# Causal rotary attention and routed expert products added to the input

A Trainium2 kernel in raw Bass, and a series of changes to it. Each change is traced through the code, then its result is given.

The kernel normalises 512-token batches, projects them to queries, keys and values, and runs causal attention over 16 heads taken in 8 pairs, one pair per unit. Tokens are also scattered to tiles sorted by expert, multiplied by that expert's weights and gathered back, and both results are added to the input. PE does all products and transposes, with float32r operands split into high and low parts. ACT copies and exponentiates, DVE forms the low parts and reductions, Pool builds masks and moves rows by index, and SP issues plain DMAs. Scores live in `ps_s`, everything else rotates through the four `ps_g` banks in the order of `uses`; named semaphores and PE's `until` list order the engines.

## The inputs

The reference program's inputs, by name, type and shape:

~~~text
L0_attn_x: float32 [16, 512, 256]
L0_attn_wqkv: float32 [3072, 256]
L0_attn_wo: float32 [256, 1024]
L0_attn_q_norm_w: float32 [64]
L0_attn_k_norm_w: float32 [64]
L0_ffn_gate_w: float32 [8, 256]
L0_ffn_expert_w: float32 [8, 256, 256]
~~~

## The kernel

This version passes the check below. Parts that the changes do not touch are left out, as marked.

~~~python
from contextlib import ExitStack
from functools import lru_cache
import numpy as np
import concourse.bass as bass
from concourse import mybir
from concourse.alu_op_type import AluOpType as ALU
ACT = mybir.ActivationFunctionType
AX = mybir.AxisListType
F32 = mybir.dt.float32
F32R = mybir.dt.float32r
BF16 = mybir.dt.bfloat16
U32 = mybir.dt.uint32
I32 = mybir.dt.int32
P = 128
HEADS = 16
D = 64
HEADS_OF_PAIR = 2
PAIRS = HEADS // HEADS_OF_PAIR
SCALE = D ** -0.5
RMS_EPS = 1e-6
LN_EPS = 1e-5
MASKED = -1e30
TERMS = ((0, 0), (0, 1), (1, 0))
ITEMS = (1, 3, 2, 0)
BANKS = 4
GROUP = 2
DEPTH = 3
LAST = (1, 1, 1, 2, 2, 2, 3, 3, 3, 4, 4, 4, 5, 5, 5)
STATS_PAIR = 4
NORM_PAIR = 5
XT_PAIR = 6
START_PAIR = 1
CHOOSE_PAIR = 7
class Seen:
    def __init__(self, eng):
        self.eng, self.n = eng, {}
    def __call__(self, sem, by=1):
        self.n[sem] = self.n.get(sem, 0) + by
        return self.n[sem]
def block_program(nc, x, wqkv_t, wo_t, norm_w, rope_cos, rope_sin, expert_t, out):
    B, T, C = x.shape
    NT = T // P
    NC = C // P
    E = expert_t.shape[2]
    PW = 2 * D
    U = B * PAIRS
    G = B // GROUP
    GT = GROUP * NT
    NS = GT + E - 1
    assert PW == P and E == PAIRS and C == 2 * P and T == 512 and B % GROUP == 0 and GROUP == 2
    x_rows = x.rearrange("b (t p) c -> b p t c", p=P)
    out_rows = out.rearrange("b (t p) c -> b p t c", p=P)
    with ExitStack() as ctx:
        def sb(name, shape, dt=F32):
            return ctx.enter_context(nc.sbuf_tensor(name, shape, dt))
        def sem(name):
            return ctx.enter_context(nc.semaphore(name))
        w_qkv = sb("w_qkv", [P, 2, NC, E + PAIRS * 3 * PW], F32R)
        w_out = sb("w_out", [P, 2, PAIRS, C], F32R)
        t_cos = sb("t_cos", [P, NT, 2, D])
        t_sin = sb("t_sin", [P, NT, 2, D])
        nw = sb("nw", [P, 2, D])
        ident = sb("ident", [P, P])
        ident_b = sb("ident_b", [P, P], BF16)
        mask_b = sb("mask_b", [P, P], BF16)
        ident_x = sb("ident_x", [P, P], BF16)
        mask_x = sb("mask_x", [P, P], BF16)
        counts_i = sb("counts_i", [P, NS], I32)
        tile_no = sb("tile_no", [P, NS])
        thresholds = sb("thresholds", [P, GT])
        tri_b = sb("tri_b", [P, P], BF16)
        ones_b = sb("ones_b", [P, P], BF16)
        before = sb("before", [P, E, E])
        neg_half = sb("neg_half", [P, 2, 4])
        xin = sb("xin", [P, NT, C])
        xn = sb("xn", [P, GROUP, NT, C])
        acc = sb("acc", [P, 4, NT, C])
        xn_t = sb("xn_t", [P, 2, NC, T], F32R)
        ln_stat = sb("ln_stat", [P, NT, 6])
        ln_mv = sb("ln_mv", [P, NT, 2])
        ln_ve = sb("ln_ve", [P, NT])
        ln_rstd = sb("ln_rstd", [P, NT])
        top = sb("top", [P, NT, 8])
        top_i = sb("top_i", [P, NT, 8], U32)
        chosen = sb("chosen", [P, NT])
# ... lines 86 to 120 left out
        w_dram = nc.dram_tensor("w_dram", [E, P, 2, NC, C], F32).ap()
        x_dram = [nc.dram_tensor(f"x_dram{n}", [NS * P, C], F32).ap() for n in range(2)]
        y_dram = [nc.dram_tensor(f"y_dram{n}", [NS * P, C], F32).ap() for n in range(2)]
        ps_s = [ctx.enter_context(nc.psum_tensor(f"ps_s{i}", [P, 2, 512], F32)) for i in range(2)]
        ps_g = [ctx.enter_context(nc.psum_tensor(f"ps_g{i}", [P, 512], F32)) for i in range(BANKS)]
# ... lines 126 to 129 left out
        s_iota_dve = sem("s_iota_dve")
        s_pool_self = sem("s_pool_self")
        s_dve_self = sem("s_dve_self")
        s_masks_pe = sem("s_masks_pe")
# ... lines 134 to 194 left out
        def live(u):
            return 0 <= u < U
        def pair_of(u):
            return u % PAIRS
        def batch_of(u):
            return u // PAIRS
        def gate_cols(u):
            return E if pair_of(u) == 0 else 0
        def tile(t):
            return slice(t * P, (t + 1) * P)
        def width(k):
            return (ITEMS[k] + 1) * P
        def turns_x(u):
            return pair_of(u) == XT_PAIR and 0 <= batch_of(u) and batch_of(u) + 1 < B
        def ranks_in(u):
            return batch_of(u) // GROUP if live(u) and u % (GROUP * PAIRS) == PAIRS - 1 else None
        def slots_in(u):
            return ranks_in(u - 1)
        @lru_cache(None)
        def sorted_tiles(u):
            found = []
            for g in range(G):
                for s in range(NS):
                    if u == (U - 6 + LAST[s] if g == G - 1 else min(U - 6, g * GROUP * PAIRS + 13 + s)):
                        found.append(g * NS + s)
            return tuple(found)
        def back_in(u):
            for b in range(B):
                g, half = divmod(b, GROUP)
                if u == (U + half if g == G - 1 else g * GROUP * PAIRS + 28 + 3 * half):
                    return b
            return None
        def added_in(u):
            for b in range(B):
                g, half = divmod(b, GROUP)
                if u == (U + 1 + half if g == G - 1 else min(U, g * GROUP * PAIRS + 30 + 3 * half)):
                    return b
            return None
        def projection(u):
            if not 3 <= u < U + 3:
                return None
            return divmod(u - 3, 2)
        def prob_at(k):
            return sum(width(n) for n in range(k))
        def narrow(k):
            return ITEMS[k] <= 1
        def pt_parts(k):
            return ((0, 2),) if narrow(k) else ((0, 1), (1, 2))
        def pt_count(u, k, part):
            return sum(len(pt_parts(n)) for n in range(NT)) * u + sum(len(pt_parts(n)) for n in range(k)) + part + 1
        @lru_cache(None)
        def uses(u):
            found = []
            tiles = sorted_tiles(u)
            if live(u - 1):
                found += ["pt2.0", "pt2.1", "pt3.0"]
            found += [f"xs{i}" for i in tiles[0:2]]
            if live(u + 1):
                found += ["qkv3"]
            found += [f"ex{i}" for i in tiles[0:1]] + [f"xs{i}" for i in tiles[2:3]]
            if live(u - 1):
                found += ["o"]
            found += [f"ex{i}" for i in tiles[1:3]]
            if turns_x(u):
                found += ["xt0", "xt1"]
            if projection(u):
                found += ["proj"]
            if live(u + 1):
                found += ["kt", "qt"]
            if live(u + 2):
                found += ["qkv0"]
            if live(u):
                found += ["pt0.0"]
            if live(u + 2):
                found += ["qkv1", "qkv2"]
            if ranks_in(u) is not None:
                found += ["rank"]
            if live(u):
                found += ["pt1.0", "pt1.1"]
            return tuple(found)
        @lru_cache(None)
        def uses_until(u):
            return NC if u < -1 else uses_until(u - 1) + len(uses(u - 1))
        def g_bank(u, use):
            return (uses_until(u) + uses(u).index(use)) % BANKS
        def qkv_bank(u, t):
            return g_bank(u - 1 if t >= 3 else u - 2, f"qkv{t}")
        def qk_bank(u, n):
            return g_bank(u - 1, ("kt", "qt")[n])
        def xt_bank(b, c):
            return g_bank((b - 1) * PAIRS + XT_PAIR, f"xt{c}") if b else c
        def row_parts(b):
            return (slice(0, 2), slice(2, NT)) if b == B - 1 else (slice(0, NT),)
        def scatters(u):
            for n in range(3):
                g = slots_in(u - 1 - n)
                if g is not None and g < G - 1:
                    return g, range(3 * n, min(3 * n + 3, GT))
            for n in range(2):
                g = slots_in(u - n)
                if g == G - 1:
                    return g, range(NT * n, NT * n + NT)
            return None
        def gathers(u):
            found = []
            for n in range(2):
                b = back_in(u - n)
                if b is not None and b < B - GROUP:
                    found.append((b, range(2 * n, 2 * n + 2)))
                elif b is not None and n == 0:
                    found.append((b, range(NT)))
            return found
        def gathered(b):
            return xn[:, b % GROUP, :, :] if b >= B - GROUP else y_back[:, :, :]
        def back_sem(b):
            return (s_y_last[b % GROUP], 16 * NT) if b >= B - GROUP else (s_y_back[b % 2], NT * loads(b))
        def loads(i, of=2):
            return 16 * (i // of + 1)
        staged = (prob_t[:, :, :, :].rearrange("p a t n -> p (a t n)"), prob[:, :, :].rearrange("p h n -> p (h n)"),
                  acc[:, 0:2, :, :].rearrange("p a t c -> p (a t c)"))
        def weight_chunks():
            stop = (0, E + 3 * PW, E + PAIRS * 3 * PW // 2, E + PAIRS * 3 * PW)
            places = ((0, 0), (0, stop[1]), (0, 2 * stop[1]), (0, stop[1] + stop[2]), (1, 0), (2, 0))
            for n, (to, at) in enumerate(places):
                c, first, last = n % NC, stop[n // NC], stop[n // NC + 1]
                yield w_qkv[:, :, c, first:last], wqkv_t[:, c, first:last], staged[to][:, at:at + last - first]
        wo_raw = acc[:, 2:4, :, :].rearrange("p a t (n c) -> p (a t n) c", c=C)
        we_raw = y_back[:, :, :].rearrange("p (n k) c -> p n k c", n=2)
        @block.sync
        def _(sp):
# ... lines 325 to 352 left out
            def store(i):
                g, s = divmod(i, NS)
                sp.wait_ge(s_ys, i + 1)
                sp.dma_start(y_dram[g % 2][s * P:(s + 1) * P, :], y_rows_s[:, i % 2, :]).then_inc(s_y_stored[i % 2], 16)
            def unit(u):
# ... lines 358 to 370 left out
                    store(i)
                    if i + DEPTH < G * NS:
                        fetch(i + DEPTH)
                b = added_in(u)
                if b is not None:
                    for n, rows in enumerate(row_parts(b)):
                        sp.wait_ge(s_y_added, b + 1 + n)
                        sp.dma_start(out_rows[b][:, rows, :], acc[:, b % 4, rows, :]).then_inc(s_out_stored[b % 2], 16)
            for u in units:
                unit(u)
            for n in range(2):
                sp.wait_ge(s_out_stored[n], 16 * (B // 2 + n))
        @block.gpsimd
        def _(pool):
            seen = Seen(pool)
            pool.memset(ident[:, :], 0.0)
            pool.memset(ident_b[:, :], 0.0)
            pool.memset(mask_b[:, :], 0.0)
            pool.memset(ident_x[:, :], 0.0)
            pool.memset(mask_x[:, :], 0.0)
            pool.memset(tri_b[:, :], 0.0)
            pool.memset(ones_b[:, :], 1.0)
            pool.memset(before[:, :, :], 0.0)
            pool.memset(onehot_b[:, GT * E:], 0.0)
            pool.memset(xn[:, 1, 0, :], 0.0).then_inc(s_x_zero, 1)
            pool.memset(neg_half[:, :, :], -0.5)
            pool.memset(qk_sq[:, :, :, D:D + 1], D * RMS_EPS)
            pool.iota(counts_i[:, :], [[1, NS]], base=0, channel_multiplier=0).then_inc(s_pool_self, 1)
            pool.wait_ge(s_pool_self, seen(s_pool_self))
            for m in (ident, ident_b):
                pool.affine_select(out=m[:, :], in_=m[:, :], compare_op=ALU.not_equal, fill=1.0,
                                   base=0, pattern=[[-1, P]], channel_multiplier=1)
            pool.affine_select(out=mask_b[:, :], in_=mask_b[:, :], compare_op=ALU.is_ge, fill=MASKED,
                               base=0, pattern=[[-1, P]], channel_multiplier=1)
            pool.affine_select(out=ident_x[:, 0:D], in_=ident_x[:, 0:D], compare_op=ALU.not_equal, fill=1.0,
                               base=-D, pattern=[[-1, D]], channel_multiplier=1)
            pool.affine_select(out=ident_x[:, D:P], in_=ident_x[:, D:P], compare_op=ALU.not_equal, fill=1.0,
                               base=0, pattern=[[-1, D]], channel_multiplier=1)
            pool.affine_select(out=mask_x[:, 0:D], in_=mask_x[:, 0:D], compare_op=ALU.is_ge, fill=MASKED,
                               base=-D, pattern=[[-1, D]], channel_multiplier=1)
            pool.affine_select(out=mask_x[:, D:P], in_=mask_x[:, D:P], compare_op=ALU.is_ge, fill=MASKED,
                               base=0, pattern=[[-1, D]], channel_multiplier=1).then_inc(s_pool_self, 1)
            pool.wait_ge(s_pool_self, seen(s_pool_self))
            pool.affine_select(out=mask_x[:, D:P], in_=mask_x[:, D:P], compare_op=ALU.is_ge, fill=MASKED,
                               base=D - 1, pattern=[[0, D]], channel_multiplier=-1)
            pool.affine_select(out=tri_b[:, :], in_=tri_b[:, :], compare_op=ALU.is_ge, fill=1.0,
                               base=0, pattern=[[-1, P]], channel_multiplier=1).then_inc(s_masks_pe, 1)
            pool.affine_select(out=before[:, :, :], in_=before[:, :, :], compare_op=ALU.is_ge, fill=1.0,
                               base=0, pattern=[[-1, E], [1, E]], channel_multiplier=0)
            pool.tensor_copy(tile_no[:, :], counts_i[:, :]).then_inc(s_iota_dve, 1)
            def row_deviations(b):
                pool.wait_ge(s_var_pool, b + 1)
                pool.tensor_tensor(ln_rstd[:, :], ln_ve[:, :], neg_half[:, 0, :], ALU.pow).then_inc(s_rstd_dve, 1)
            def rotate(u, t):
                cos, sin, rot = [y.rearrange("p (h two d) -> p h two d", two=2, d=D // 2)
                                 for y in (qk_cos[:, t % 2, :], qk_sin[:, t % 2, :], qk_rot[:, t, :])]
                pool.wait_ge(s_products, NT * u + t + 1)
                for a in range(2):
                    r = pool.tensor_tensor(rot[:, :, a, :], cos[:, :, a, :], sin[:, :, 1 - a, :], ALU.add)
                r.then_inc(s_rot, 1)
            def scale(u, ts):
                pool.wait_ge(s_sums, NT * u + ts[-1] + 1)
                pool.tensor_tensor(rms_inv[:, ts[0]:ts[-1] + 1, :], ss[:, ts[0]:ts[-1] + 1, :], neg_half[:, :, :],
                                   ALU.pow).then_inc(s_pool_self, 1)
                pool.wait_ge(s_pool_self, seen(s_pool_self))
                for t in ts:
                    rot = qk_rot[:, t, :].rearrange("p (n d) -> p n d", d=D)
                    r = pool.tensor_tensor(rot, rot, rms_inv[:, t, :].unsqueeze(2).to_broadcast([P, 4, D]), ALU.mult)
                return r
            def scatter_rows(g, ts):
                pool.wait_ge(s_slots, g + 1)
                if g == 0 and ts.start == 0:
                    pool.wait_ge(s_zeroed, 32)
                for t in ts:
                    pool.indirect_dma_start(x_dram[g % 2], bass.IndirectOffsetOnAxis(ap=slot_i[:, g % 2, t:t + 1], axis=0),
                                            xn[:, t // NT, t % NT, :], None).then_inc(s_scattered, 16)
            def gather_rows(b, ts):
                g, half = divmod(b, GROUP)
                for n in range(2):
                    pool.wait_ge(s_y_stored[n], 16 * ((NS * (g + 1) + 1 - n) // 2))
                if 1 <= b < B - GROUP:
                    pool.wait_ge(s_y_added, b)
                for t in ts:
                    at = slot_i[:, g % 2, half * NT + t:half * NT + t + 1]
                    pool.indirect_dma_start(gathered(b)[:, t, :], None, y_dram[g % 2],
                                            bass.IndirectOffsetOnAxis(ap=at, axis=0)).then_inc(back_sem(b)[0], 16)
            def unit(u):
                if live(u + 1):
# ... lines 459 to 475 left out
            for table in (t_cos, t_sin):
                r = pool.tensor_copy(table[:, :, 1, :], table[:, :, 0, :])
            r.then_inc(s_pool_self, 1)
            pool.wait_ge(s_pool_self, seen(s_pool_self))
            for table in (t_cos, t_sin):
                for t in range(NT):
# ... lines 482 to 486 left out
        def _(act):
            def take_xt(b):
                for c in range(NC):
                    act.wait_ge(s_xt, NC * b + c + 1)
                    act.activation(xn_t[:, 0, c, :], ps_g[xt_bank(b, c)][:, :], ACT.Copy).then_inc(s_xt_hi, 1)
            def take_qkv(u, t):
                gate = gate_cols(u)
                ps = ps_g[qkv_bank(u, t)][:, gate:]
                n = NT * u + t
                act.wait_ge(s_qkv, n + 1)
                if n >= 2:
                    act.wait_ge(s_sums, n - 1)
                act.activation(qk_sq[:, t % 2, :, 0:D], ps[:, 0:2 * PW].rearrange("p (n d) -> p n d", d=D), ACT.Square)
                if gate:
                    act.activation(scores_g[:, t, :], ps_g[qkv_bank(u, t)][:, 0:E], ACT.Copy).then_inc(s_gate, 1)
                act.activation(v[:, u % 3, t, :], ps[:, 2 * PW:3 * PW], ACT.Copy).then_inc(s_v, 1)
            def take_qk(u):
                for n, dst in enumerate((k_t, q_t)):
                    act.wait_ge(s_qk_t, 2 * u + n + 1)
                    act.activation(dst[:, 0, :], ps_g[qk_bank(u, n)][:, :], ACT.Copy).then_inc(s_qk_hi, 1)
            def softmax(u, k):
                i, w, n = ITEMS[k], width(k), NT * u + k
                act.wait_ge(s_max, n + 1)
                if n == 0:
                    act.wait_ge(s_w_free, 6)
                for h in range(HEADS_OF_PAIR):
                    r = act.activation(prob[:, h, prob_at(k):prob_at(k) + w], ps_s[n % 2][:, h, 0:w], ACT.Exp, bias=neg_max[:, i, h:h + 1],
                                       scale=1.0, accum_out=row_sum[:, u % 2, k, h:h + 1])
                    r.then_inc(s_prob, 1)
            def take_pt(u, k):
                i, w = ITEMS[k], width(k)
                if u == 0 and k == 0:
                    act.wait_ge(s_w_free, 4)
                for part, (h0, h1) in enumerate(pt_parts(k)):
                    act.wait_ge(s_pt, pt_count(u, k, part))
                    act.activation(prob_t[:, h0:h1, 0:i + 1, tile(i)],
                                   ps_g[g_bank(u + k // 2, f"pt{k}.{part}")][:, 0:(h1 - h0) * w].rearrange("p (h j q) -> p h j q",
                                                                                                 h=h1 - h0, q=P),
                                   ACT.Copy).then_inc(s_prob_t, 1)
            def scale_probs(u, k):
                n, w = NT * u + k, width(k)
                act.wait_ge(s_inv, 2 * u + k // 2 + 1)
                for h in range(HEADS_OF_PAIR):
                    r = act.activation(prob[:, h, prob_at(k):prob_at(k) + w], prob[:, h, prob_at(k):prob_at(k) + w], ACT.Copy, scale=sum_inv[:, k, h:h + 1])
                r.then_inc(s_narrow, 1)
            def split_weights(n):
                act.wait_ge(s_wo_loaded, 16)
                act.activation(w_out[:, 0, n, :], wo_raw[:, n, :], ACT.Copy)
                act.wait_ge(s_we_loaded[n % 2], loads(n))
                if n >= 2:
                    act.wait_ge(s_we_stored[n % 2], loads(n - 2))
                act.activation(w_tile[:, n % 2, 0, :, :], we_raw[:, n % 2, :, :], ACT.Copy).then_inc(s_split_hi, 1)
            def take_o(u):
                act.wait_ge(s_o, u + 1)
                act.activation(o_t[:, 0, u % 4, :], ps_g[g_bank(u + 1, "o")][:, :], ACT.Copy).then_inc(s_o_hi, 1)
            def take_xs(u, i):
                act.wait_ge(s_xs_t, i + 1)
                act.activation(x_cols_s[:, i % DEPTH, 0, :, :].rearrange("p c t -> p (c t)"), ps_g[g_bank(u, f"xs{i}")][:, 0:C],
                               ACT.Copy).then_inc(s_xs_hi, 1)
            def take_ys(u, i):
                act.wait_ge(s_expert, i + 1)
                if i >= 2:
                    act.wait_ge(s_y_stored[i % 2], loads(i - 2))
                act.activation(y_rows_s[:, i % 2, :], ps_g[g_bank(u, f"ex{i}")][:, 0:C], ACT.Copy).then_inc(s_ys, 1)
            def unit(u):
                tiles = sorted_tiles(u)
                if live(u - 1):
                    take_pt(u - 1, 2)
                    take_pt(u - 1, 3)
                for i in tiles[0:2]:
                    take_xs(u, i)
                if live(u + 1):
                    take_qkv(u + 1, 3)
                if live(u):
                    softmax(u, 0)
                    softmax(u, 1)
                if u == -1:
                    for n in range(2, 6):
                        high_weights(n)
                for i in tiles[0:1]:
                    take_ys(u, i)
                for i in tiles[2:3]:
                    take_xs(u, i)
                if live(u - 1):
                    take_o(u - 1)
                if live(u):
                    scale_probs(u, 0)
                if turns_x(u):
                    take_xt(batch_of(u) + 1)
                for i in tiles[1:3]:
                    take_ys(u, i)
                if 0 <= u < E:
                    split_weights(u)
                if live(u + 1):
                    take_qk(u + 1)
                if live(u):
                    softmax(u, 2)
                if live(u + 2):
                    take_qkv(u + 2, 0)
                if live(u):
                    take_pt(u, 0)
                if live(u + 2):
                    take_qkv(u + 2, 1)
# ... lines 590 to 596 left out
            def high_weights(n):
                dst, src, raw = tuple(weight_chunks())[n]
                act.wait_ge(w_loaded[n], 16)
                act.activation(dst[:, 0, :], raw, ACT.Copy).then_inc(s_w_hi, 1)
# ... lines 601 to 606 left out
        def _(pe):
            until = [() for _ in range(BANKS)]
            def bank(i, *released):
                for sem, n in until[i]:
                    pe.wait_ge(sem, n)
                until[i] = released
                return ps_g[i]
            def product(ps, lhs, rhs, parts):
                for c in parts:
                    for a, b in TERMS:
                        r = pe.matmul(ps, lhs(a, c), rhs(b, c), start=(c == parts[0] and (a, b) == TERMS[0]),
                                      stop=(c == parts[-1] and (a, b) == TERMS[-1]))
                return r
            def transpose_xn(b):
                pe.wait_ge(s_xn_pe, b + 1)
                for c in range(NC):
                    ps = bank(xt_bank(b, c), (s_xt_lo, NC * b + c + 1))
                    for t in range(NT):
                        r = pe.transpose(ps[:, tile(t)], xn[:, b % GROUP, t, tile(c)], ident[:, :])
                    r.then_inc(s_xt, 1)
            def qkv(u, t):
                b, gate = batch_of(u), gate_cols(u)
                at = E - gate + pair_of(u) * 3 * PW
                if pair_of(u) == 0 and t == 0:
                    pe.wait_ge(s_xt_lo, NC * (b + 1))
                if u in (1, PAIRS // 2) and t == 0:
                    pe.wait_ge(s_w_free, 4 if u == 1 else 6)
                n = NT * u + t
                product(bank(qkv_bank(u, t), (s_products, n + 1))[:, 0:gate + 3 * PW], lambda a, c: xn_t[:, a, c, tile(t)],
                        lambda w, c: w_qkv[:, w, c, at:at + gate + 3 * PW], range(NC)).then_inc(s_qkv, 1)
            def transpose_xs(u, i):
                pe.wait_ge(s_xs_loaded[i % DEPTH], loads(i, DEPTH))
                ps = bank(g_bank(u, f"xs{i}"), (s_xs_lo, i + 1))
                for c in range(NC):
                    r = pe.transpose(ps[:, tile(c)], x_rows_s[:, i % DEPTH, tile(c)], ident[:, :])
                r.then_inc(s_xs_t, 1)
            def expert(u, i):
                pe.wait_ge(s_xs_lo, i + 1)
                pe.wait_ge(s_w_tile[i % DEPTH], loads(i, DEPTH))
                product(bank(g_bank(u, f"ex{i}"), (s_ys, i + 1))[:, 0:C], lambda a, c: x_cols_s[:, i % DEPTH, a, c, :],
                        lambda w, c: w_tile[:, i % DEPTH, w, c, :], range(NC)).then_inc(s_expert, 1)
            def ranks(u):
                g, n = ranks_in(u), (GT + 1) * E
                pe.wait_ge(s_onehot, GROUP * (g + 1))
                ps = bank(g_bank(u, "rank"), (s_rank_taken, g + 1))
                pe.matmul(ps[:, 0:n], tri_b[:, :], onehot_b[:, :], start=True, stop=False, skip_group_check=True)
                for back in range(1, GT + 1):
                    r = pe.matmul(ps[:, back * E:n], ones_b[:, :], onehot_b[:, 0:n - back * E], start=False,
                                  stop=(back == GT), skip_group_check=True)
                r.then_inc(s_rank, 1)
            def project(u):
                group, half = projection(u)
                pe.wait_ge(s_o_lo, 2 * group + 2)
                pe.wait_ge(s_wo_split, pair_of(2 * group) + 2)
                ps = bank(g_bank(u, "proj"), (s_proj_added, u - 2))
                for t in (2 * half, 2 * half + 1):
                    r = product(ps[:, (t % 2) * C:(t % 2 + 1) * C], lambda a, n: o_t[:, a, (2 * group + n) % 4, tile(t)],
                                lambda w, n: w_out[:, w, pair_of(2 * group + n), :], range(2))
                r.then_inc(s_proj, 1)
            def transpose_qk(u):
                pe.wait_ge(s_scaled, u + 1)
                for n in range(2):
                    ps = bank(qk_bank(u, n), (s_qk_lo, 2 * u + n + 1))
                    for t in range(NT):
                        r = pe.transpose(ps[:, tile(t)], qk_rot[:, t, tile(1 - n)], ident[:, :])
                    r.then_inc(s_qk_t, 1)
            def scores(u, k0):
                n0 = NT * u + k0
                if k0 == 0:
                    pe.wait_ge(s_qk_lo, 2 * (u + 1))
                if n0 >= 2:
                    pe.wait_ge(s_prob, 2 * n0)
                for half in range(2):
                    for n in (n0, n0 + 1):
                        at = ITEMS[n - NT * u] * P
                        for h in range(HEADS_OF_PAIR):
                            ident_h, mask_h = (ident_b, mask_b) if h == half else (ident_x, mask_x)
                            rows = slice(h * D, (h + 1) * D)
                            pe.matmul(ps_s[n % 2][:, h, at + half * D:at + P], ident_h[rows, :], mask_h[rows, half * D:P],
                                      start=(half == 0), stop=False, skip_group_check=True)
                for n in (n0, n0 + 1):
                    i, w = ITEMS[n - NT * u], width(n - NT * u)
                    for m, (a, b) in enumerate(TERMS):
                        for h in range(HEADS_OF_PAIR):
                            rows = slice(h * D, (h + 1) * D)
                            r = pe.matmul(ps_s[n % 2][:, h, 0:w], q_t[rows, a, tile(i)], k_t[rows, b, 0:w],
                                          start=False, stop=(m == 2), skip_group_check=True)
                    r.then_inc(s_scores, 1)
            def transpose_probs(u, k):
                n = NT * u + k
                pe.wait_ge(s_narrow if narrow(k) else s_wide, 2 * u + k // 2 + 1)
                for part, (h0, h1) in enumerate(pt_parts(k)):
                    ps = bank(g_bank(u + k // 2, f"pt{k}.{part}"), (s_prob_t, pt_count(u, k, part)))
                    for h in range(h0, h1):
                        for j in range(ITEMS[k] + 1):
                            r = pe.transpose(ps[:, tile((h - h0) * (ITEMS[k] + 1) + j)], prob[:, h, prob_at(k) + j * P:prob_at(k) + (j + 1) * P], ident[:, :])
                    r.then_inc(s_pt, 1)
            def values(u):
                pe.wait_ge(s_prob_t, pt_count(u, NT - 1, 0))
                ps = bank(g_bank(u + 1, "o"), (s_o_lo, u + 1))
                for j in range(NT):
                    for h in range(HEADS_OF_PAIR):
                        rows = slice(h * D, (h + 1) * D)
                        r = pe.matmul(ps[rows, j * P:], v[:, u % 3, j, rows], prob_t[:, h, j, j * P:],
                                      start=(j == 0), stop=(j == NT - 1), skip_group_check=True)
                r.then_inc(s_o, 1)
            def unit(u):
                tiles = sorted_tiles(u)
                if live(u):
                    scores(u, 0)
                if live(u - 1):
                    transpose_probs(u - 1, 2)
                    transpose_probs(u - 1, 3)
                for i in tiles[0:2]:
                    transpose_xs(u, i)
                if live(u + 1):
                    qkv(u + 1, 3)
                for i in tiles[0:1]:
                    expert(u, i)
                for i in tiles[2:3]:
                    transpose_xs(u, i)
                if live(u - 1):
                    values(u - 1)
                if live(u):
                    scores(u, 2)
                for i in tiles[1:3]:
                    expert(u, i)
                if turns_x(u):
                    transpose_xn(batch_of(u) + 1)
                if projection(u):
                    project(u)
                if live(u + 1):
                    transpose_qk(u + 1)
                if live(u + 2):
                    qkv(u + 2, 0)
                if live(u):
                    transpose_probs(u, 0)
                if live(u + 2):
                    qkv(u + 2, 1)
                    qkv(u + 2, 2)
                if ranks_in(u) is not None:
                    ranks(u)
                if live(u):
                    transpose_probs(u, 1)
            pe.wait_ge(s_masks_pe, 1)
            transpose_xn(0)
            pe.wait_ge(s_w_free, 2)
            for u in units:
                unit(u)
        @block.vector
        def _(dve):
            seen = Seen(dve)
            def own(r):
                r.then_inc(s_dve_self, 1)
                dve.wait_ge(s_dve_self, seen(s_dve_self))
            def row_stats(b):
                if b >= 1:
                    dve.wait_ge(s_x_loaded, 16 * b)
                for t in range(NT):
                    r = dve.bn_stats(ln_stat[:, t, :], xin[:, t, :])
                own(r)
                for t in range(NT):
                    r = dve.bn_aggr(ln_mv[:, t, :], ln_stat[:, t, :])
                own(r)
                dve.tensor_scalar(ln_ve[:, :], ln_mv[:, :, 1], LN_EPS, None, ALU.add).then_inc(s_var_pool, 1)
            def normalise_x(b):
                dve.wait_ge(s_rstd_dve, b + 1)
                if b == 1:
                    dve.wait_ge(s_zeroed, 32)
                if b >= GROUP:
                    dve.wait_ge(s_scattered, 16 * GT * (b // GROUP))
                for t in range(NT):
                    r = dve.tensor_scalar(xn[:, b % GROUP, t, :], xin[:, t, :], ln_mv[:, t, 0:1], ln_rstd[:, t:t + 1],
                                          ALU.subtract, ALU.mult)
                r.then_inc(s_xn_pe, 1)
            def take_xt(b):
                for c in range(NC):
                    dve.wait_ge(s_xt_hi, NC * b + c + 1)
                    dve.tensor_tensor(xn_t[:, 1, c, :], ps_g[xt_bank(b, c)][:, :],
                                      xn_t[:, 0, c, :].bitcast(F32), ALU.subtract).then_inc(s_xt_lo, 1)
            def start_rows(b):
                if b >= 4:
                    dve.wait_ge(s_out_stored[b % 2], loads(b - 4))
                dve.tensor_tensor(acc[:, b % 4, :, :], xin[:, :, :], xn[:, b % GROUP, :, :], ALU.add).then_inc(s_x_free, 1)
            def choose(b):
# ... lines 792 to 798 left out
                own(dve.tensor_copy(chosen[:, :], top_i[:, :, 0]))
                at = b % GROUP * NT
                for t in range(NT):
                    r = dve.tensor_scalar(onehot[:, at + t, :], tile_no[:, 0:E], chosen[:, t:t + 1], None, ALU.is_equal)
# ... lines 803 to 805 left out
            def take_rank(u):
                g = ranks_in(u)
                dve.wait_ge(s_rank, g + 1)
                dve.tensor_copy(rank[:, :, :].rearrange("p t e -> p (t e)"), ps_g[g_bank(u, "rank")][:, 0:(GT + 1) * E])\
                    .then_inc(s_rank_taken, 1)
# ... lines 811 to 823 left out
            def find_tiles(g):
                own(dve.tensor_tensor(end_tile[:, :], first_tile[:, :], tiles_of_e[:, :], ALU.add))
                own(dve.tensor_tensor(passed[:, :, :], tile_no[:, :].unsqueeze(2).to_broadcast([P, NS, E]),
                                      end_tile[:, :].unsqueeze(1).to_broadcast([P, NS, E]), ALU.is_ge))
                own(dve.tensor_reduce(tile_expert[:, :], passed[:, :, :], AX.X, ALU.add))
                own(dve.tensor_scalar(tile_expert[:, :], tile_expert[:, :], float(E - 1), None, ALU.min))
                dve.tensor_copy(tile_expert_i[:, g % 2, :], tile_expert[:, :]).then_inc(s_tiles, 1)
            def take_xs(u, i):
                dve.wait_ge(s_xs_hi, i + 1)
                dve.tensor_tensor(x_cols_s[:, i % DEPTH, 1, :, :].rearrange("p c t -> p (c t)"),
                                  ps_g[g_bank(u, f"xs{i}")][:, 0:C],
                                  x_cols_s[:, i % DEPTH, 0, :, :].rearrange("p c t -> p (c t)").bitcast(F32), ALU.subtract)\
                    .then_inc(s_xs_lo, 1)
            def add_experts(b, rows):
                dve.wait_ge(*back_sem(b))
                dve.wait_ge(s_proj_added, PAIRS * b + (PAIRS if rows.stop == NT else PAIRS - 1))
                dve.tensor_tensor(acc[:, b % 4, rows, :], acc[:, b % 4, rows, :], gathered(b)[:, rows, :], ALU.add)\
                    .then_inc(s_y_added, 1)
            def split_weights(n):
                dve.wait_ge(s_split_hi, n + 1)
                dve.tensor_tensor(w_out[:, 1, n, :], wo_raw[:, n, :], w_out[:, 0, n, :].bitcast(F32), ALU.subtract)\
                    .then_inc(s_wo_split, 1)
                dve.tensor_tensor(w_tile[:, n % 2, 1, :, :], we_raw[:, n % 2, :, :], w_tile[:, n % 2, 0, :, :].bitcast(F32),
                                  ALU.subtract).then_inc(s_we_split, 1)
# ... lines 848 to 858 left out
            def take_qk(u):
                for n, dst in enumerate((k_t, q_t)):
                    dve.wait_ge(s_qk_hi, 2 * u + n + 1)
                    dve.tensor_tensor(dst[:, 1, :], ps_g[qk_bank(u, n)][:, :], dst[:, 0, :].bitcast(F32), ALU.subtract)\
                        .then_inc(s_qk_lo, 1)
            def row_max(u, k):
                i, w = ITEMS[k], width(k)
                dve.wait_ge(s_scores, NT * u + k + 1)
                dve.tensor_reduce(neg_max[:, i, :], ps_s[(NT * u + k) % 2][:, :, 0:w], AX.X, ALU.max, negate=True).then_inc(s_max, 1)
            def scale_probs(u, k0):
                dve.wait_ge(s_prob, 2 * (NT * u + k0 + 2))
                dve.reciprocal(sum_inv[:, k0:k0 + 2, :], row_sum[:, u % 2, k0:k0 + 2, :]).then_inc(s_inv, 1)
                dve.wait_ge(s_inv, 2 * u + k0 // 2 + 1)
                for k in (k0, k0 + 1):
                    if not narrow(k):
                        n, w = NT * u + k, width(k)
                        for h in range(HEADS_OF_PAIR):
                            r = dve.tensor_scalar(prob[:, h, prob_at(k):prob_at(k) + w], prob[:, h, prob_at(k):prob_at(k) + w], sum_inv[:, k, h:h + 1], None,
                                                  ALU.mult)
                        r.then_inc(s_wide, 1)
            def take_o(u):
                dve.wait_ge(s_o_hi, u + 1)
                dve.tensor_tensor(o_t[:, 1, u % 4, :], ps_g[g_bank(u + 1, "o")][:, :], o_t[:, 0, u % 4, :].bitcast(F32), ALU.subtract)\
                    .then_inc(s_o_lo, 1)
            def take_projection(u):
                group, half = projection(u)
                b, i = batch_of(2 * group), g_bank(u, "proj")
                rows = slice(2 * half, 2 * half + 2)
                dve.wait_ge(s_proj, u - 2)
                if u >= 5:
                    dve.wait_ge(s_proj_added, u - 4)
                dve.tensor_tensor(acc[:, b % 4, rows, :], ps_g[i][:, :].rearrange("p (t c) -> p t c", c=C),
                                  acc[:, b % 4, rows, :], ALU.add).then_inc(s_proj_added, 1)
            def unit(u):
                tiles = sorted_tiles(u)
# ... lines 894 to 951 left out
            def low_weights(n):
                dst, src, raw = tuple(weight_chunks())[n]
                dve.wait_ge(s_w_hi, n + 1)
                dve.tensor_tensor(dst[:, 1, :], raw, dst[:, 0, :].bitcast(F32), ALU.subtract)\
                    .then_inc(s_w_free, 1)
# ... lines 957 to 965 left out
            for u in units:
                unit(u)
def rope_tables(T, half):
    f = np.float32
    expo = (np.arange(0, 2 * half, 2, dtype=f) / f(2 * half)).astype(np.float64)
    inv = (1.0 / (10000.0 ** expo).astype(f).astype(np.float64)).astype(f)
    ang = (np.arange(T, dtype=f)[:, None] * inv).astype(np.float64)
    return np.cos(ang).astype(f), np.sin(ang).astype(f)
def kernel(**inputs):
# ... lines 975 to 977 left out
    B, T, C = x.shape
# ... lines 979 to 997 left out
    args = [nc.dram_tensor(k, a.shape, mybir.dt.from_np(a.dtype), kind="ExternalInput").ap() for k, a in arrays.items()]
    args.append(nc.dram_tensor("out", x.shape, F32, kind="ExternalOutput").ap())
# ... lines 1000 to 1003 left out
~~~

## The check

Each version is built for the chip and then run in the instruction-level simulator with its race detector on. The run must end, and the outputs must be finite and agree with the reference within bounds. A version can fail by a data race (a PSUM bank conflict among them), a semaphore race, a deadlock, NaN or inf, wrong values, a read of memory that it has not written, or a refusal by the build. The simulator fills memory that was never written with NaN and refuses most reads of bytes that still belong to an earlier tile.

## Change 1, to the kernel above

~~~diff
--- before.py
+++ after.py
@@ -251,9 +251,9 @@
             found += [f"xs{i}" for i in tiles[0:2]]
             if live(u + 1):
                 found += ["qkv3"]
-            found += [f"ex{i}" for i in tiles[0:1]] + [f"xs{i}" for i in tiles[2:3]]
             if live(u - 1):
                 found += ["o"]
+            found += [f"ex{i}" for i in tiles[0:1]] + [f"xs{i}" for i in tiles[2:3]]
             found += [f"ex{i}" for i in tiles[1:3]]
             if turns_x(u):
                 found += ["xt0", "xt1"]
@@ -560,6 +560,8 @@
                 if live(u):
                     softmax(u, 0)
                     softmax(u, 1)
+                if live(u - 1):
+                    take_o(u - 1)
                 if u == -1:
                     for n in range(2, 6):
                         high_weights(n)
@@ -567,8 +569,6 @@
                     take_ys(u, i)
                 for i in tiles[2:3]:
                     take_xs(u, i)
-                if live(u - 1):
-                    take_o(u - 1)
                 if live(u):
                     scale_probs(u, 0)
                 if turns_x(u):
@@ -676,14 +676,11 @@
                     pe.wait_ge(s_qk_lo, 2 * (u + 1))
                 if n0 >= 2:
                     pe.wait_ge(s_prob, 2 * n0)
-                for half in range(2):
-                    for n in (n0, n0 + 1):
-                        at = ITEMS[n - NT * u] * P
-                        for h in range(HEADS_OF_PAIR):
-                            ident_h, mask_h = (ident_b, mask_b) if h == half else (ident_x, mask_x)
-                            rows = slice(h * D, (h + 1) * D)
-                            pe.matmul(ps_s[n % 2][:, h, at + half * D:at + P], ident_h[rows, :], mask_h[rows, half * D:P],
-                                      start=(half == 0), stop=False, skip_group_check=True)
+                for n in (n0, n0 + 1):
+                    i = ITEMS[n - NT * u]
+                    for h in range(HEADS_OF_PAIR):
+                        pe.matmul(ps_s[n % 2][:, h, tile(i)], ident_b[:, :], mask_b[:, :], start=True, stop=False,
+                                  skip_group_check=True)
                 for n in (n0, n0 + 1):
                     i, w = ITEMS[n - NT * u], width(n - NT * u)
                     for m, (a, b) in enumerate(TERMS):
@@ -721,12 +718,12 @@
                     transpose_xs(u, i)
                 if live(u + 1):
                     qkv(u + 1, 3)
+                if live(u - 1):
+                    values(u - 1)
                 for i in tiles[0:1]:
                     expert(u, i)
                 for i in tiles[2:3]:
                     transpose_xs(u, i)
-                if live(u - 1):
-                    values(u - 1)
                 if live(u):
                     scores(u, 2)
                 for i in tiles[1:3]:
~~~

The change issues values(u - 1) and take_o(u - 1) earlier in their units, moves "o" ahead in uses, and writes each head's causal mask with one full ident_b by mask_b matmul. Two things are to be checked: whether the waits among PE, ACT and DVE around the "o" bank can all be met in the new order, and whether each ps_s bank receives its mask before the scores accumulate.

`values(u - 1)` waits for `s_prob_t` at 6u, because `pt_parts` gives 1 + 2 + 2 + 1 = 6 parts a unit. ACT raises the last of them in `take_pt(u - 1, 3)`, its second call of unit u, fed by transposes that PE issues before `values`. The use four places before "o" is always a `pt` use, so `until` holds `s_prob_t` there too. ACT's `softmax(u, 0)` and `softmax(u, 1)`, now just ahead of `take_o`, need `scores(u, 0)`, the first PE call of the unit. DVE's `take_o` waits only for `s_o_hi`. Neither `values` nor ACT's `take_o` needs a later expert product, so every wait can likely be met.

`ps_s` is `[P, 2, 512]` in F32, so each head owns one 2 KiB bank. The mask matmul has `start=True`: it clears that bank's bits and writes `mask_b` into `tile(i)`. The Trainium skill's "TensorE: Matmul & The Clock Gate" states that matmuls complete in program order. Scores follow with `start=False`, overwriting columns before the diagonal and adding on it. Their 64-row products for head h all use rows h * 64, one row tile per bank.

Verdict: it passes the check.

Result: the version passed the check.

## Change 2, on top of change 1

~~~diff
--- before.py
+++ after.py
@@ -386,8 +386,6 @@
             pool.memset(ident[:, :], 0.0)
             pool.memset(ident_b[:, :], 0.0)
             pool.memset(mask_b[:, :], 0.0)
-            pool.memset(ident_x[:, :], 0.0)
-            pool.memset(mask_x[:, :], 0.0)
             pool.memset(tri_b[:, :], 0.0)
             pool.memset(ones_b[:, :], 1.0)
             pool.memset(before[:, :, :], 0.0)
@@ -402,17 +400,6 @@
                                    base=0, pattern=[[-1, P]], channel_multiplier=1)
             pool.affine_select(out=mask_b[:, :], in_=mask_b[:, :], compare_op=ALU.is_ge, fill=MASKED,
                                base=0, pattern=[[-1, P]], channel_multiplier=1)
-            pool.affine_select(out=ident_x[:, 0:D], in_=ident_x[:, 0:D], compare_op=ALU.not_equal, fill=1.0,
-                               base=-D, pattern=[[-1, D]], channel_multiplier=1)
-            pool.affine_select(out=ident_x[:, D:P], in_=ident_x[:, D:P], compare_op=ALU.not_equal, fill=1.0,
-                               base=0, pattern=[[-1, D]], channel_multiplier=1)
-            pool.affine_select(out=mask_x[:, 0:D], in_=mask_x[:, 0:D], compare_op=ALU.is_ge, fill=MASKED,
-                               base=-D, pattern=[[-1, D]], channel_multiplier=1)
-            pool.affine_select(out=mask_x[:, D:P], in_=mask_x[:, D:P], compare_op=ALU.is_ge, fill=MASKED,
-                               base=0, pattern=[[-1, D]], channel_multiplier=1).then_inc(s_pool_self, 1)
-            pool.wait_ge(s_pool_self, seen(s_pool_self))
-            pool.affine_select(out=mask_x[:, D:P], in_=mask_x[:, D:P], compare_op=ALU.is_ge, fill=MASKED,
-                               base=D - 1, pattern=[[0, D]], channel_multiplier=-1)
             pool.affine_select(out=tri_b[:, :], in_=tri_b[:, :], compare_op=ALU.is_ge, fill=1.0,
                                base=0, pattern=[[-1, P]], channel_multiplier=1).then_inc(s_masks_pe, 1)
             pool.affine_select(out=before[:, :, :], in_=before[:, :, :], compare_op=ALU.is_ge, fill=1.0,
~~~

The change removes the Pool memsets and affine_selects that fill ident_x and mask_x, together with one increment of s_pool_self and the wait paired with it. Two things are to be checked: whether every remaining wait through seen(s_pool_self) has its matching increment, and whether the s_masks_pe increment on the tri_b select covers the writes of ident, ident_b and mask_b that PE reads.

`Seen` adds one at each call, so each `pool.wait_ge(s_pool_self, seen(s_pool_self))` expects one increment more than the wait before it. `iota` carries the first increment and the wait behind it expects 1. The removed `mask_x` select carried one increment, and the removed wait was the one that counted it. In `scale` the `ALU.pow` instruction raises the semaphore directly before its wait, and the `t_cos` and `t_sin` copies are paired the same way. Increments and waits stay matched.

PE executes `pe.wait_ge(s_masks_pe, 1)` before `transpose_xn(0)`. The selects on `ident`, `ident_b` and `mask_b` are issued ahead of the one on `tri_b`. All span 128 partitions, so core k handles partitions 16k to 16k + 15 in each, and each Q7 core takes its instructions in order. The increment arrives once all eight cores have finished `tri_b`, so the three earlier tensors are complete. Their memsets stand before `iota`, whose wait remains. The mask matmuls in `scores` read only `ident_b` and `mask_b`, so they ask for nothing that was removed.

Verdict: it passes the check.

Result: the version passed the check.

## Change 3, on top of change 2

~~~diff
--- before.py
+++ after.py
@@ -251,9 +251,9 @@
             found += [f"xs{i}" for i in tiles[0:2]]
             if live(u + 1):
                 found += ["qkv3"]
+            found += [f"ex{i}" for i in tiles[0:1]] + [f"xs{i}" for i in tiles[2:3]]
             if live(u - 1):
                 found += ["o"]
-            found += [f"ex{i}" for i in tiles[0:1]] + [f"xs{i}" for i in tiles[2:3]]
             found += [f"ex{i}" for i in tiles[1:3]]
             if turns_x(u):
                 found += ["xt0", "xt1"]
@@ -386,6 +386,8 @@
             pool.memset(ident[:, :], 0.0)
             pool.memset(ident_b[:, :], 0.0)
             pool.memset(mask_b[:, :], 0.0)
+            pool.memset(ident_x[:, :], 0.0)
+            pool.memset(mask_x[:, :], 0.0)
             pool.memset(tri_b[:, :], 0.0)
             pool.memset(ones_b[:, :], 1.0)
             pool.memset(before[:, :, :], 0.0)
@@ -400,6 +402,11 @@
                                    base=0, pattern=[[-1, P]], channel_multiplier=1)
             pool.affine_select(out=mask_b[:, :], in_=mask_b[:, :], compare_op=ALU.is_ge, fill=MASKED,
                                base=0, pattern=[[-1, P]], channel_multiplier=1)
+            for rows, first in ((slice(0, D), D), (slice(D, P), 0)):
+                pool.affine_select(out=ident_x[rows, :], in_=ident_x[rows, :], compare_op=ALU.not_equal, fill=1.0,
+                                   base=first, pattern=[[-1, P]], channel_multiplier=1)
+                pool.affine_select(out=mask_x[rows, :], in_=mask_x[rows, :], compare_op=ALU.is_ge, fill=MASKED,
+                                   base=first, pattern=[[-1, P]], channel_multiplier=1)
             pool.affine_select(out=tri_b[:, :], in_=tri_b[:, :], compare_op=ALU.is_ge, fill=1.0,
                                base=0, pattern=[[-1, P]], channel_multiplier=1).then_inc(s_masks_pe, 1)
             pool.affine_select(out=before[:, :, :], in_=before[:, :, :], compare_op=ALU.is_ge, fill=1.0,
@@ -547,8 +554,6 @@
                 if live(u):
                     softmax(u, 0)
                     softmax(u, 1)
-                if live(u - 1):
-                    take_o(u - 1)
                 if u == -1:
                     for n in range(2, 6):
                         high_weights(n)
@@ -556,6 +561,8 @@
                     take_ys(u, i)
                 for i in tiles[2:3]:
                     take_xs(u, i)
+                if live(u - 1):
+                    take_o(u - 1)
                 if live(u):
                     scale_probs(u, 0)
                 if turns_x(u):
@@ -663,11 +670,14 @@
                     pe.wait_ge(s_qk_lo, 2 * (u + 1))
                 if n0 >= 2:
                     pe.wait_ge(s_prob, 2 * n0)
-                for n in (n0, n0 + 1):
-                    i = ITEMS[n - NT * u]
-                    for h in range(HEADS_OF_PAIR):
-                        pe.matmul(ps_s[n % 2][:, h, tile(i)], ident_b[:, :], mask_b[:, :], start=True, stop=False,
-                                  skip_group_check=True)
+                for half in range(2):
+                    for n in (n0, n0 + 1):
+                        at = ITEMS[n - NT * u] * P
+                        for h in range(HEADS_OF_PAIR):
+                            ident_h, mask_h = ((ident_b, mask_b), (ident_x, mask_x))[h]
+                            rows = slice((h ^ half) * D, (h ^ half) * D + D)
+                            pe.matmul(ps_s[n % 2][:, h, at + half * D:at + P], ident_h[rows, :], mask_h[rows, half * D:P],
+                                      start=(half == 0), stop=False, skip_group_check=True)
                 for n in (n0, n0 + 1):
                     i, w = ITEMS[n - NT * u], width(n - NT * u)
                     for m, (a, b) in enumerate(TERMS):
@@ -705,12 +715,12 @@
                     transpose_xs(u, i)
                 if live(u + 1):
                     qkv(u + 1, 3)
-                if live(u - 1):
-                    values(u - 1)
                 for i in tiles[0:1]:
                     expert(u, i)
                 for i in tiles[2:3]:
                     transpose_xs(u, i)
+                if live(u - 1):
+                    values(u - 1)
                 if live(u):
                     scores(u, 2)
                 for i in tiles[1:3]:
~~~

The change returns "o", values and take_o to their later places, fills ident_x and mask_x by partition halves, and builds the mask from two half-height matmuls per head. Two things are to be checked: whether base in each sliced affine_select gives ident_x and mask_x matching rows in both halves, and whether the two products leave the causal mask in every ps_s bank for both heads.

Both sliced selects use the same `base=first`, pattern and multiplier. For channel c, `ident_x` has its one at column first + c, and `mask_x` keeps zeros through column first + c, so the rows match in each half. The cores that do this work are what fails. The full-height select on `mask_b` gives partitions 64-79 to core 4. The select on `ident_x` over `slice(D, P)` starts at partition 64; with the cores counted from an instruction's first partition, core 0 takes 64-79. The Trainium skill's "GPSIMD Engine Reference" states that a core starts the next instruction when its own share is done, and consecutive Pool instructions are no barrier between cores. The last Pool wait is behind `iota`, ahead of the `mask_b` select. Core 0 can therefore read those sixteen partitions while core 4 still reads them, which can corrupt data on the chip.

In `scores`, `(h ^ half) * D` gives head 0 rows 0-63 and then rows 64-127. Two row tiles then write one `ps_s` bank with no wait between, a second fault. PE reaches it only after `s_masks_pe`, so the Pool race is met first.

Verdict: it fails with a data race.

Result: the version failed with a data race.

~~~text
RaceCondition: Serialization hazard (Pool instruction with Q7 core 4 reading SBUF partitions 64-79 then Pool instruction with Q7 core 0 reading SBUF partitions 64-79): the earlier instruction is Pool instruction #21 and engine Pool is only synchronized with Pool instructions through #18 when the current instruction issues; two Q7 cores both reading, or both writing, the same 16 SBUF partitions at the same time can corrupt data and hang the Pool engine (seen on trn2 hardware). Make the Pool engine wait for the earlier instruction's completion before it issues the current one.
Earlier instruction:
[cut]
~~~

## Change 4, on top of change 2

~~~diff
--- before.py
+++ after.py
@@ -63,8 +63,6 @@
         ident = sb("ident", [P, P])
         ident_b = sb("ident_b", [P, P], BF16)
         mask_b = sb("mask_b", [P, P], BF16)
-        ident_x = sb("ident_x", [P, P], BF16)
-        mask_x = sb("mask_x", [P, P], BF16)
         counts_i = sb("counts_i", [P, NS], I32)
         tile_no = sb("tile_no", [P, NS])
         thresholds = sb("thresholds", [P, GT])
@@ -251,9 +249,9 @@
             found += [f"xs{i}" for i in tiles[0:2]]
             if live(u + 1):
                 found += ["qkv3"]
+            found += [f"ex{i}" for i in tiles[0:1]] + [f"xs{i}" for i in tiles[2:3]]
             if live(u - 1):
                 found += ["o"]
-            found += [f"ex{i}" for i in tiles[0:1]] + [f"xs{i}" for i in tiles[2:3]]
             found += [f"ex{i}" for i in tiles[1:3]]
             if turns_x(u):
                 found += ["xt0", "xt1"]
~~~

The change removes the ident_x and mask_x allocations and lists "o" after the first "ex" and third "xs" entries in uses, leaving the PE and ACT call order as it is. Two things are to be checked: whether the waits kept in until protect each bank and can be met in PE's issue order, and whether no remaining line refers to ident_x or mask_x.

In a unit with three tiles and `qkv3`, `uses` now runs `xs`, `xs`, `qkv3`, `ex`, `xs`, `o`, while PE issues `values` ahead of that `ex` and third `xs`. The three swapped uses are consecutive, so with `BANKS = 4` they fall in three different banks, and each bank keeps the same sequence of users in both orders. `bank` waits for what `until[i]` holds, the release of PE's last user of bank i. For "o" that user is the second `xs`, four positions earlier, released by `s_xs_lo`. DVE raises it after ACT's `take_xs`, called before `take_o`, and PE's `transpose_xs`, issued before `values`. Fewer uses in front leave an earlier `xs` or a `pt` use there, released by calls that also come before. ACT and DVE find the bank through the same `g_bank`. Every bank is protected and every wait can be met.

`ident_x` and `mask_x` were named in their allocations, Pool's memsets and selects, and the mask matmuls. The version it starts from fills neither and builds the mask from `ident_b[:, :]` and `mask_b[:, :]`. Only the two `sb` lines were left.

Verdict: it passes the check.

Result: the version passed the check.
